# A change to a kernel

A Trainium2 kernel in raw Bass. Each change is traced through the code before it is run; then its result is given, and at the end why.

## The inputs

From the reference program:

~~~python
kernel_name = 'mk_flamingo_gated_d1_seqx_r2_0bf9e9'
~~~

The reference program's inputs, by name, type and shape:

~~~text
x: float32 [16, 256, 1024]
ctx_512: float32 [16, 256, 256]
g_xattn: float32 [1]
g_ffn: float32 [1]
L0_ffn_w_cls: float32 [64, 1024]
L0_ffn_bias: float32 [64]
L0_ffn_w_gate_up: float32 [32, 1024, 1024]
L0_ffn_w_down: float32 [32, 512, 1024]
~~~

## The kernel

This version passes the check below. Parts that the changes do not touch are left out, as marked.

~~~python
from contextlib import ExitStack
import concourse.bass as bass
from concourse import mybir
F32 = mybir.dt.float32
F16 = mybir.dt.float16
I32 = mybir.dt.int32
U32 = mybir.dt.uint32
ALU = mybir.AluOpType
ACT = mybir.ActivationFunctionType
AXX = mybir.AxisListType.X
P = 128
D = 32
# ... lines 13 to 16 left out
T2 = S // P
H = NH * D
KB = H // P
NROUTED = 32
NALL = 64
TOPK = 8
CAP = 512
CT = CAP // P
# ... lines 25 to 35 left out
NO_SLOT = float(1 << 20)
# ... lines 37 to 44 left out
LATE_BATCHES = 4
class Tally:
    def __init__(self, engine, sem, base=0):
        self.engine, self.sem, self.base, self.n = engine, sem, base, 0
    def add(self, instruction):
        instruction.then_inc(self.sem, 1)
        self.n += 1
        return self.base + self.n
    def wait(self, value=None):
        self.engine.wait_ge(self.sem, self.base + self.n if value is None else value)
    def close(self, steps):
        assert self.n == steps, (self.n, steps)
def gated_block_kernel(nc, x, ctx_512, g_xattn, g_ffn, w_cls, bias, w_gate_up, w_down, out, nb=16, ne=NROUTED):
    ntok = nb * S
    nq = ne + 1
    cut = nb - LATE_BATCHES
# ... lines 61 to 67 left out
    lists = nc.dram_tensor("lists", [(NROUTED + 1) * CAP, 2], I32).ap()
# ... lines 69 to 71 left out
    with ExitStack() as whole:
        stack = [whole]
        def sb(name, shape, dt=F32):
            return stack[-1].enter_context(nc.sbuf_tensor(name, shape, dt))
        def sem(name):
            return whole.enter_context(nc.semaphore(name))
        psum = whole.enter_context(nc.psum_tensor("psum", [P, 8, 512], F32))
        ident = sb("ident", [P, P], F16)
        spare = sb("spare", [P, 5])
        filled = sb("filled", [1, NROUTED + 1], I32)
        before_cut = sb("before_cut", [1, 1])
        nothing = sb("nothing", [P, 1])
        xgt = sb("xgt", [P, 2, KB, CAP], F16)
# ... lines 85 to 126 left out
        iota_e = sb("iota_e", [P, NROUTED])
        slot0 = sb("slot0", [P, NROUTED])
        token = sb("token", [P, T2, TOPK])
# ... lines 130 to 137 left out
        top = sb("top", [P, T2, TOPK])
        topi = sb("topi", [P, T2, TOPK], U32)
        topf = sb("topf", [P, T2, TOPK])
        left = sb("left", [P, T2, NALL])
        mask = sb("mask", [P, T2, NALL], F16)
# ... lines 143 to 147 left out
        wtree = sb("wtree", [P, 2 * T2, NROUTED // 2])
        wpair = sb("wpair", [P, T2, 2])
        wroot = sb("wroot", [P, T2, 1])
        coef = sb("coef", [P, T2, NROUTED])
        pos = sb("pos", [P, T2, NROUTED])
        place = sb("place", [P, T2, NROUTED])
        carry = sb("carry", [P, NROUTED])
        hot = sb("hot", [P, T2, TOPK, NROUTED])
        pick = sb("pick", [P, 2, T2, TOPK, NROUTED])
# ... lines 157 to 165 stand in the diff
        stack.pop()
        first.close()
        xg = sb("xg", [P, CT, 2, H], F16)
        wraw = sb("wraw", [P, CHUNKS, 2048])
        wgu = sb("wgu", [P, FB, 2, 2, HALF], F16)
        sg = sb("sg", [P, 2, CAP])
        a32 = sb("a32", [P, 2, CAP])
        sb("gap_a", [P, 512])
        apair = sb("apair", [P, 2, FB, CAP], F16)
        sb("gap_b", [P, 1024])
        wdn = sb("wdn", [P, 2, 2, 2048], F16)
        ys = sb("ys", [P, 2, CT, H])
# ... lines 178 to 186 left out
        ps_g16 = [psum[:, 6, :].bitcast(F16), psum[:, 7, :].bitcast(F16)]
# ... lines 188 to 196 left out
        lists_out = [sem("lists_out0"), sem("lists_out1")]
# ... lines 198 to 201 left out
        first_in = [sem(f"first_in{c}") for c in range(CT)]
        filled_set = sem("filled_set")
# ... lines 204 to 227 left out
        x2_ready = sem("x2_ready")
        xhi_ready = sem("xhi_ready")
        xs_ready = sem("xs_ready")
        lneg_ready, lexp_ready = sem("lneg_ready"), sem("lexp_ready")
# ... lines 232 to 239 stand in the diff
        gu_full = sem("gu_full")
        sg_ready, a32_ready = sem("sg_ready"), sem("a32_ready")
        ahi_ready, alo_ready = sem("ahi_ready"), sem("alo_ready")
        y_full, y_free = sem("y_full"), sem("y_free")
        def on(b, lag):
            return not isinstance(b, int) or 0 <= b + lag < nb
        def at_step(b, n):
            return isinstance(b, int) and b == n
# ... lines 248 to 250 left out
        def nth_fill(step, name):
            if isinstance(step, int):
                return sum(len(fills_of(i)) for i in range(-2, step)) + fills_of(step).index(name) + 1
# ... lines 254 to 266 left out
        def x_bank(name, b):
            n = nth_fill(b, name) if isinstance(b, int) else nth_fill(2, name)
            return n % 2
        def before(name, b):
            if isinstance(b, int):
# ... lines 272 to 277 left out
        def nth_norm1(b):
            return 2 * b - 2 + (max(0, 3 - b) if isinstance(b, int) else 0)
        def nth_norm2(b):
            return 2 * b + 5 - (max(0, b + 4 - nb) if isinstance(b, int) else 0)
# ... lines 282 to 287 left out
                step(2 * i + lead + 1, 0)
            for b in range(nb - 3, nb + 3):
                step(b, b % 2)
        def early(b):
# ... lines 292 to 299 stand in the diff
            step(0, 0, False)
            step(1, 1, False)
            trips = (nq - 4) // 2
            with eng.Fori(0, trips) as i:
                step(2 * i + 2, 0, False)
                step(2 * i + 3, 1, False)
# ... lines 306 to 312 stand in the diff
        block = whole.enter_context(nc.Block())
        @block.sync
        def _(sp):
# ... lines 316 to 325 left out
            def load_c(b):
                if not is_first(b):
                    sp.wait_ge(kd_ready, b)
                sp.dma_start(cx[:], c_v[b].rearrange("p t (k d) -> p t k d", d=D)).then_inc(cx_in, 16)
            def q_high_rows(b, par, hf):
                for name in (f"Q{2 * hf}", f"Q{2 * hf + 1}"):
                    sp.wait_ge(*q_taken(b, name))
                for c in range(1 if is_first(b) else 2):
# ... lines 334 to 347 left out
            def load_v(b, par):
                if not (isinstance(b, int) and b < 2):
# ... lines 350 to 353 left out
            def maxima_rows(b, par, hf):
# ... lines 355 to 357 left out
                for part in range(2):
                    sp.dma_start(qs[96 + part:97 + part, par, hs:hs + NH // 2, :],
                                 mrow[16 * part:16 * part + 16, hf, :]).then_inc(mrow_in[hf], 16)
# ... lines 361 to 383 left out
            def step(b, par):
                if at_step(b, nb - 1):
                    for half_out in lists_out:
                        sp.wait_ge(half_out, 8 * T2 * TOPK * cut)
# ... lines 388 to 424 left out
                if on(b, 2):
# ... lines 426 to 429 left out
                    elif not at_step(b, -1):
# ... lines 431 to 440 left out
            def weights(e, i):
                if not is_first(e):
# ... lines 443 to 446 left out
                if i < FB:
                    for h in range(2):
                        sp.dma_start(wraw[:, i, h * HALF:(h + 1) * HALF].rearrange("p (k f) -> p k f", k=KB),
# ... lines 450 to 454 left out
            def get_gslots(e, par):
                if isinstance(e, int) and e == 2:
                    first_wait(sp)
                elif not (isinstance(e, int) and e < 2):
                    sp.wait_ge(gathered, 16 * CT * (e - 2))
# ... lines 460 to 462 left out
                step(b, b % 2)
            def step2(e, par, last):
                if is_first(e):
# ... lines 466 to 477 stand in the diff
                    for i in (0, 1, 2):
                        weights(e + 1, i)
                if not isinstance(e, int) or e + 2 < nq:
                    get_gslots(e + 2, par)
                if not last:
# ... lines 483 to 485 left out
            sp.wait_ge(added, 16 * CT * nq)
        @block.gpsimd
        def _(pool):
            def const(ins):
                ins.then_inc(pool_order, 1)
                pool_n[0] += 1
                pool.wait_ge(pool_order, pool_n[0])
            pool_n = [0]
            const(pool.iota(empty[:], pattern=[[0, (NROUTED + 1) * CT], [0, 2]], base=int(NO_SLOT), channel_multiplier=0))
            pool.memset(ident[:], 0.0).then_inc(consts, 1)
            pool.wait_ge(consts, 1)
            const(pool.affine_select(out=ident[:], in_=ident[:], compare_op=ALU.not_equal, fill=1.0, base=0,
                                     pattern=[[-1, P]], channel_multiplier=1))
            const(pool.memset(ones[:], 1.0))
            const(pool.memset(identf[:], 0.0))
            const(pool.affine_select(out=identf[:], in_=identf[:], compare_op=ALU.not_equal, fill=1.0, base=0,
                                     pattern=[[-1, P]], channel_multiplier=1))
            const(pool.memset(vf[:, :, :, :, D:], 1.0))
            const(pool.affine_select(out=tri[:], in_=ones[:], compare_op=ALU.is_gt, fill=0.0, base=0,
# ... lines 505 to 513 stand in the diff
            const(pool.memset(spare[:, 3:4], 0.0))
            const(pool.memset(carry[:], 0.0))
            const(pool.memset(kd[:, :, :, 96:], 0.0))
            const(pool.memset(kd[:, :, :, 96:98], M_SCALE))
            pool.memset(half[:], -0.5).then_inc(consts, 1)
            pool.wait_ge(consts, 2)
            chain = const
# ... lines 521 to 527 left out
            def low_q(b, k):
                taken, n = q_taken(b, f"Q{k}")
                pool.wait_ge(taken, n)
                pool.tensor_tensor(ql[:, k // 2, 2 * (k % 2):2 * (k % 2) + 2], qf[:, k % 2],
                                   qh[:, k // 2, 2 * (k % 2):2 * (k % 2) + 2], ALU.subtract).then_inc(qlo_ready, 1)
            def max_pairs(b, hf):
# ... lines 534 to 536 left out
                chain(pool.tensor_scalar(mneg[:], mx[:, :, hf * 16:hf * 16 + 16], -1.0 / M_SCALE, None, ALU.mult))
                chain(pool.tensor_copy(mpair[:, hf, :, 0, :], mneg[:]))
                pool.tensor_tensor(mpair[:, hf, :, 1, :], mneg[:], mpair[:, hf, :, 0, :], ALU.subtract).then_inc(mpair_ready, 1)
            def factors(b):
# ... lines 541 to 543 left out
                chain(pool.tensor_tensor(wsel[:], score[:], mask[:], ALU.mult))
# ... lines 545 to 552 left out
                chain(pool.tensor_tensor(wrec[:], wroot[:], wroot[:], ALU.mult))
                chain(pool.tensor_tensor(wzero[:], wpair[:, :, 1:2], wrec[:], ALU.mult))
                chain(pool.tensor_scalar(wzero[:], wzero[:], ROUTE_SCALE, 1.0, ALU.mult, ALU.add))
                chain(pool.tensor_tensor(wfac[:], wzero[:], wrec[:], ALU.mult))
                chain(pool.tensor_tensor(wfac[:, :, 0], wfac[:, :, 0], tg_ff[:].to_broadcast([P, T2]), ALU.mult))
                chain(pool.tensor_tensor(coef[:], wsel[:, :, 0:NROUTED], wfac[:].to_broadcast([P, T2, NROUTED]), ALU.mult))
            def picks(b, part):
                sums = pick[:].rearrange("p w t k e -> p (w t k) e")
                picked_t = picked[:].rearrange("p w n -> p (w n)").unsqueeze(2)
                if part == 0:
                    pool.wait_ge(list_ready, b + 1)
                    for w, src in ((0, place), (1, coef)):
                        chain(pool.tensor_tensor(pick[:, w], hot[:], src[:].unsqueeze(2).to_broadcast([P, T2, TOPK, NROUTED]),
                                                 ALU.mult))
# ... lines 567 to 570 left out
            def entries(b, par):
                if b > 1:
                    pool.wait_ge(lists_out[par], 8 * T2 * TOPK * (b - par))
                pool.tensor_scalar(dest[:, par], picked[:, 0], NO_SLOT, None, ALU.add).then_inc(pool_order, 1)
                pool.tensor_copy(entry[:, par, :, 1].bitcast(F32), picked[:, 1]).then_inc(pool_order, 1)
                pool_n[0] += 2
                chain(pool.tensor_copy(entry[:, par, :, 0], token[:].rearrange("p t k -> p (t k)")))
                pool.tensor_scalar(token[:], token[:], float(S), None, ALU.add).then_inc(entry_ready, 1)
            def scatter(b, par, first, last, after=None):
                if b == 0 and first == 0:
                    pool.wait_ge(lists_set, 16)
                pool.wait_ge(entry_ready, b + 1)
                if after is not None:
                    pool.wait_ge(v_full, after)
                for n in range(first, last):
                    pool.indirect_dma_start(
# ... lines 587 to 599 stand in the diff
                pool.wait_ge(xg_clear, 1)
                chain(pool.tensor_tensor(spare[:, 2:3], spare[:, 3:4], spare[:, 3:4], ALU.mult))
                gather_rows(0, 0)
            def gather_rows(e, par):
                rows = cut * S if is_first(e) else ntok
                for c in range(CT):
                    pool.indirect_dma_start(
                        out=xg[:, c].rearrange("p a h -> p (a h)"), out_offset=None, in_=pairs[0:rows],
                        in_offset=bass.IndirectOffsetOnAxis(ap=gslots[:, par, c, 0:1].bitcast(U32), axis=0),
# ... lines 609 to 614 stand in the diff
                        picks(b - 3, 0)
                    if kv == 0 and on(b, 2):
                        norm1(b + 2)
                    if kv == 0 and on(b, 0):
                        max_pairs(b, 1)
                    if kv == 0 and on(b, -3) and not early(b):
                        picks(b - 3, 1)
                    if kv == 1 and at_step(b, nb - 1):
# ... lines 623 to 628 stand in the diff
                        norm2(b - 1)
                    if kv == 5 and on(b, 1):
                        max_pairs(b + 1, 0)
                    if kv in Q_SLOT and on(b, 2):
# ... lines 633 to 650 stand in the diff
                        low_q(b + 2, 3)
            for b in range(-2, nb + 3):
                step(b, b % 2)
            n0 = pool_n[0]
            def carry_wait(n):
                pool.wait_ge(pool_order, n0 + n)
                pool.tensor_tensor(spare[:, 2:3], spare[:, 3:4], spare[:, 3:4], ALU.mult).then_inc(pool_order, 1)
            pool.wait_ge(pairs_out, 16 * nb)
            pool.wait_ge(x2_out, 16 * nb)
            def gather(e, par):
                pool.wait_ge(gslots_in[par], 8 * e + 16 if par == 0 else 8 * (e + 1))
                pool.wait_ge(gt_full, 8 * e)
                carry_wait(0 if isinstance(e, int) and e == 1 else (CT + 1) * (e - 2) + 1)
                gather_rows(e, par)
            def add(e, par, last):
                pool.wait_ge(slots_in[par], 8 * e + 16 if par == 0 else 8 * (e + 1))
                if not is_first(e):
                    pool.wait_ge(added, 16 * CT * e)
                for i, c in enumerate(BLOCK_ORDER):
                    pool.wait_ge(y_free, 8 * e + 2 * (i + 1) + Y_FREE)
                    carry_wait((CT + 1) * e + i + 2 - (max(0, e + 3 - nq) if isinstance(e, int) else 0))
                    pool.indirect_dma_start(
                        out=o_rows, out_offset=bass.IndirectOffsetOnAxis(ap=slots[:, par, c, 0:1].bitcast(U32), axis=0),
                        in_=ys[:, par, c, :], in_offset=None, bounds_check=ntok - 1, oob_is_err=False,
                        compute_op=ALU.add).then_inc(added, 16)
            def step2(e, par, last):
# ... lines 677 to 685 stand in the diff
            pool.wait_ge(added, 16 * CT * nq)
        @block.scalar
        def _(act):
            act.wait_ge(consts, 2)
            act.activation(nothing[:], ident[:, 0:1], ACT.Copy).then_inc(y_free, Y_FREE)
            def constants():
                act.wait_ge(small_in, 64)
                act.activation(tgate[:], gates[:], ACT.Tanh).then_inc(setup_act, 1)
                act.activation(wcpair[:, 0, :], wcraw, ACT.Copy, scale=W_SCALE).then_inc(setup_act, 1)
# ... lines 695 to 700 left out
            def norm_q(b, t):
                if t == 0:
                    act.wait_ge(nmr_ready, nth_norm1(b))
                    if not is_first(b):
# ... lines 705 to 707 left out
            def hi_k(b, c):
                if c == 0:
                    act.wait_ge(cx_in, 16 * (b + 1))
                    if not is_first(b):
                        act.wait_ge(k_in[1], 32 * b)
                act.activation(kd[:, :, :, c * D:(c + 1) * D], cx[:], ACT.Copy, scale=C_SCALE).then_inc(khi_ready, 1)
            def hi_x(b, t, c):
                if t == 0 and c == 0:
                    act.wait_ge(nmr_ready, nth_norm2(b))
                    if not is_first(b):
# ... lines 718 to 722 left out
            def q_stack(b, k):
# ... lines 724 to 731 left out
                act.activation(qf[:, k % 2], rows, ACT.Copy).then_inc(x_free[x], 1)
            def m_rows(b, hf):
# ... lines 734 to 737 left out
                act.activation(mrow[:, hf, :], ps_x16[x][0:32, 0:S], ACT.Copy).then_inc(x_free[x], 1)
# ... lines 739 to 743 left out
            def exps(b, kv, tt):
# ... lines 745 to 747 left out
                for pr in range(2):
                    act.wait_ge(t_full, 32 * b + 4 * kv + 2 * tt + pr + 1)
                    act.activation(prob[:, u, 512 * pr:512 * pr + 512], ps_t[:, pr], ACT.Exp,
                                   scale=1.0 / (XS_SCALE * C_SCALE * float(D) ** 0.5)).then_inc(t_free, 1)
            def take_heads(b, kv):
# ... lines 753 to 756 left out
                act.activation(ot[:, kv % 2], ps_v, ACT.Copy).then_inc(v_free, 1)
# ... lines 758 to 764 left out
            def dn_hi(e, n2):
                act.wait_ge(w_in[FB + n2], 32 * (e + 1))
                if not is_first(e):
                    act.wait_ge(y_full, 8 * e)
                act.activation(wdn[:, n2, 0], wraw[:, FB + n2], ACT.Copy, scale=W_SCALE).then_inc(wdn_hi, 1)
# ... lines 770 to 774 left out
            def act_hi(e, j):
# ... lines 776 to 779 left out
                act.activation(apair[:, 0, j], a32[:, j % 2], ACT.Copy).then_inc(ahi_ready, 1)
            def y_out(e, par, i, n2):
                c = BLOCK_ORDER[i]
                act.wait_ge(y_full, 8 * e + 2 * i + n2 + 1)
                if not (isinstance(e, int) and e < 2) and i == 0 and n2 == 0:
                    act.wait_ge(added, 16 * CT * (e - 1))
                act.activation(ys[:, par, c, n2 * 512:(n2 + 1) * 512], psum[:, Y_BANK[i] + n2, :], ACT.Copy,
                               scale=slots[:, par, c, 1:2].bitcast(F32)).then_inc(y_free, 1)
            def step(b, par):
                for kv in range(KV):
# ... lines 790 to 840 left out
                        hi_x(b - 1, 1, 0)
                    if kv == 7 and on(b, 2):
                        q_stack(b + 2, 3)
# ... lines 844 to 855 stand in the diff
                    for half_out in lists_out:
                        act.wait_ge(half_out, 8 * T2 * TOPK * nb)
                act.dma_start(slots[:, par], lists_v[e]).then_inc(slots_in[par], 16)
            def step2(e, par, last):
                if is_first(e):
# ... lines 861 to 874 left out
                act.wait_ge(slots_in[par], 8 * e + 16 if par == 0 else 8 * (e + 1))
                if is_first(e):
                    act.wait_ge(x2_out, 16 * nb)
# ... lines 878 to 889 stand in the diff
                        gu_hi(e + 1, 1, i)
                if not last:
                    if not is_first(e):
# ... lines 893 to 897 left out
        def _(dve):
            setup = Tally(dve, dve_order)
            def link(ins, tally):
                tally.add(ins)
                tally.wait()
            dve.wait_ge(consts, 2)
            dve.memset(spare[:, 0:1], 0.0).then_inc(a32_ready, FREE)
            dve.memset(spare[:, 1:2], 0.0).then_inc(gt_free, FREE)
            def constants():
                dve.wait_ge(setup_act, 2)
                dve.tensor_copy(tg_at[:], tgate[:, 0:1]).then_inc(setup_dve, 1)
                dve.tensor_scalar(tg_ff[:], tgate[:, 1:2], ROUTE_SCALE / (A_SCALE * W_SCALE), None, ALU.mult).then_inc(setup_dve, 1)
                dve.scalar_tensor_tensor(out=wcpair[:, 1, :], in0=wcraw, scalar=W_SCALE, in1=wcpair[:, 0, :],
                                         op0=ALU.mult, op1=ALU.subtract).then_inc(setup_dve, 1)
            def router_rows():
                for u in range(2):
                    dve.wait_ge(wc_t, u + 1)
                    dve.tensor_copy(wc[:, :, u, :], ps_w16[:, 0:KB * NALL].rearrange("p (k e) -> p k e", k=KB)).then_inc(setup_dve, 1)
# ... lines 916 to 921 left out
            def norm_var(which, tally):
                tally.wait()
# ... lines 924 to 926 left out
                tally.wait()
                scale = XS_SCALE ** -2
                dve.tensor_scalar(veps[:, which], mv[:, which, :, 1], scale, LN_EPS * scale, ALU.mult, ALU.add).then_inc(var_ready, 1)
            def norm_shift(which, n):
                dve.wait_ge(rstd_ready, n)
                dve.scalar_tensor_tensor(out=nmr[:, which], in0=mv[:, which, :, 0], scalar=-1.0, in1=rstd[:, which],
                                         op0=ALU.mult, op1=ALU.mult).then_inc(nmr_ready, 1)
# ... lines 934 to 936 left out
            def low_k(b):
                dve.wait_ge(khi_ready, 2 * b + 2)
                dve.scalar_tensor_tensor(out=kd[:, :, :, D:2 * D].rearrange("p t k d -> p (t k) d"),
                                         in0=cx[:].rearrange("p t k d -> p (t k) d"), scalar=C_SCALE,
                                         in1=kd[:, :, :, 0:D].rearrange("p t k d -> p (t k) d"),
                                         op0=ALU.mult, op1=ALU.subtract).then_inc(kd_ready, 1)
# ... lines 943 to 951 left out
            def heads_out(b, kv, tally):
                dve.wait_ge(o_full, 8 * b + kv + 1)
                link(dve.reciprocal(recip[:], ps_o[:, :, :, D]), tally)
                dve.tensor_tensor(at[:, :, G * kv:G * kv + G, :], ps_o[:, :, :, 0:D],
                                  recip[:].unsqueeze(3).to_broadcast([P, T2, G, D]), ALU.mult).then_inc(o_free, 1)
            def residual(b, tally):
# ... lines 958 to 962 left out
                dve.scalar_tensor_tensor(out=x2[:].rearrange("p t h -> p (t h)"), in0=at[:].rearrange("p t h d -> p (t h d)"),
                                         scalar=tg_at[:], in1=xr[:].rearrange("p t h -> p (t h)"),
                                         op0=ALU.mult, op1=ALU.add).then_inc(x2_ready, 1)
# ... lines 966 to 968 left out
            def low_x(b, t):
                dve.wait_ge(xhi_ready, 4 * b + 2 * t + 2)
                dve.tensor_tensor(xs[:, t, 1], xn[:, t], xs[:, t, 0], ALU.subtract).then_inc(xs_ready, 1)
            def bc(ap, shape):
                return ap.to_broadcast(shape)
            def router_a(b, tally):
# ... lines 975 to 980 left out
                dve.tensor_scalar(lneg[:], lmax[:], -1.0 / (XS_SCALE * W_SCALE), None, ALU.mult).then_inc(lneg_ready, 1)
            def router_b(b, tally):
# ... lines 983 to 992 left out
                tally.wait()
            def router_i(b, tally):
                if not is_first(b):
                    dve.wait_ge(entry_ready, b)
                tally.wait()
# ... lines 998 to 1001 left out
                tally.wait()
                dve.tensor_tensor(mask[:], left[:], biased[:], ALU.not_equal).then_inc(mask_ready, 1)
                tally.add(dve.tensor_copy(topf[:], topi[:]))
            def router_w(b, tally):
                dve.wait_ge(mask_ready, b + 1)
                tally.wait()
                link(dve.tensor_tensor(wsel[:], score[:], mask[:], ALU.mult), tally)
                tally.add(dve.tensor_reduce(wsum[:, :, 0], wsel[:], AXX, ALU.add))
                tally.add(dve.tensor_reduce(wzero[:, :, 0], wsel[:, :, NROUTED:], AXX, ALU.add))
                tally.wait()
                link(dve.tensor_scalar(wsum[:], wsum[:], ROUTE_EPS, None, ALU.add), tally)
                link(dve.reciprocal(wrec[:], wsum[:]), tally)
                link(dve.tensor_tensor(wzero[:], wzero[:], wrec[:], ALU.mult), tally)
                link(dve.tensor_scalar(wzero[:], wzero[:], ROUTE_SCALE, 1.0, ALU.mult, ALU.add), tally)
                link(dve.scalar_tensor_tensor(out=wfac[:, :, 0], in0=wzero[:, :, 0], scalar=tg_ff[:], in1=wrec[:, :, 0],
                                              op0=ALU.mult, op1=ALU.mult), tally)
                link(dve.tensor_tensor(coef[:], wsel[:, :, 0:NROUTED], bc(wfac[:], [P, T2, NROUTED]), ALU.mult), tally)
            def positions(b, tally):
                x = x_bank("C", step_r(b, "C"))
                dve.wait_ge(x_full, of_r(b, "C"))
                px = ps_x[x][:, 0:3 * NROUTED].rearrange("p (t e) -> p t e", t=3)
                link(dve.tensor_tensor(pos[:], px[:, 0:2], bc(carry[:].unsqueeze(1), [P, T2, NROUTED]), ALU.add), tally)
                dve.tensor_tensor(carry[:], px[:, 2], carry[:], ALU.add).then_inc(x_free[x], 1)
                tally.wait()
                link(dve.tensor_tensor(place[:], pos[:], bc(slot0[:].unsqueeze(1), [P, T2, NROUTED]), ALU.add), tally)
                link(dve.scalar_tensor_tensor(out=place[:], in0=pos[:], scalar=float(CAP), in1=place[:],
                                              op0=ALU.is_lt, op1=ALU.mult), tally)
                dve.tensor_tensor(hot[:].rearrange("p t k e -> p (t k) e"),
                                  bc(iota_e[:].unsqueeze(1), [P, T2 * TOPK, NROUTED]),
                                  bc(topf[:].rearrange("p t k -> p (t k)").unsqueeze(2), [P, T2 * TOPK, NROUTED]),
# ... lines 1032 to 1053 stand in the diff
                    dve.wait_ge(entry_ready, b)
                for w, src in ((0, place), (1, coef)):
                    for t in range(T2):
                        tally.add(dve.tensor_tensor(pick[:, w, t], hot[:, t], bc(src[:, t].unsqueeze(1), [P, TOPK, NROUTED]), ALU.mult))
            def entries_b(b, par, tally):
                tally.wait()
                link(dve.tensor_reduce(picked[:], pick[:].rearrange("p w t k e -> p w (t k) e"), AXX, ALU.add), tally)
                if not (isinstance(b, int) and b < 2):
                    dve.wait_ge(lists_out[par], 8 * T2 * TOPK * (b - par))
                tally.add(dve.tensor_scalar(dest[:, par], picked[:, 0], NO_SLOT, None, ALU.add))
                tally.add(dve.tensor_copy(entry[:, par, :, 1].bitcast(F32), picked[:, 1]))
                link(dve.tensor_copy(entry[:, par, :, 0], token[:].rearrange("p t k -> p (t k)")), tally)
                dve.tensor_scalar(token[:], token[:], float(S), None, ALU.add).then_inc(entry_ready, 1)
                dve.wait_ge(entry_ready, b + 1)
            N_A, N_OUT, N_R1, N_R2, N_W, N_R3 = 7, 1, 7, 26, 9, 8
# ... lines 1069 to 1075 stand in the diff
                return orders(3) + own(3) * (b - 3)
            def gu_lo(e, j, h):
                dve.wait_ge(wgu_hi, 2 * FB * e + 2 * j + h + 1)
                dve.scalar_tensor_tensor(out=wgu[:, j, h, 1], in0=wraw[:, j, h * HALF:(h + 1) * HALF], scalar=W_SCALE,
                                         in1=wgu[:, j, h, 0], op0=ALU.mult, op1=ALU.subtract).then_inc(wgu_lo, 1)
            def dn_lo(e, n2):
                dve.wait_ge(wdn_hi, 2 * e + n2 + 1)
                dve.scalar_tensor_tensor(out=wdn[:, n2, 1], in0=wraw[:, FB + n2], scalar=W_SCALE, in1=wdn[:, n2, 0],
                                         op0=ALU.mult, op1=ALU.subtract).then_inc(wdn_lo, 1)
            def take_t(e, u):
                c, part = u // 2, u % 2
                dve.wait_ge(gt_full, 8 * e + u + 1)
                dve.tensor_copy(xgt[:, part, :, c * P:(c + 1) * P],
                                (ps_early16 if is_first(e) else ps_g16)[u % 2].rearrange("p (k t) -> p k t", k=KB)).then_inc(gt_free, 1)
            def gate_up(e, j):
# ... lines 1091 to 1093 left out
                if not (isinstance(n, int) and n < 2):
                    dve.wait_ge(alo_ready, n - 1)
                dve.scalar_tensor_tensor(out=a32[:, j % 2], in0=ps_gu[:, j % 2, 1],
                                         scalar=A_SCALE / (XS_SCALE * W_SCALE), in1=sg[:, j % 2],
                                         op0=ALU.mult, op1=ALU.mult).then_inc(a32_ready, 1)
            def act_lo(e, j):
                n = FB * e + j
                dve.wait_ge(ahi_ready, n + 1)
                dve.tensor_tensor(apair[:, 1, j], a32[:, j % 2], apair[:, 0, j], ALU.subtract).then_inc(alo_ready, 1)
            def step(b, par):
# ... lines 1104 to 1109 left out
                for kv in range(KV):
                    scored(kv, 0)
                    if kv == 0 and early(b) and on(b, -3):
# ... lines 1113 to 1128 left out
                    if kv == 7 and at_step(b, nb):
                        low_x(b - 1, 1)
                        gu_lo(0, 1, 1)
                        router_w(b - 2, tally)
                        gate_up(0, 0)
                        gu_lo(0, 2, 0)
                        act_lo(0, 0)
                    if kv == 7 and at_step(b, nb + 1):
# ... lines 1137 to 1144 stand in the diff
                    if kv < 3 and on(b, -1):
                        heads_out(b - 1, kv + KV - 3, tally)
                    if kv >= 3 and on(b, 0):
                        heads_out(b, kv - 3, tally)
# ... lines 1149 to 1159 left out
                    if kv == 1 and at_step(b, nb):
                        gu_lo(0, 0, 0)
# ... lines 1162 to 1164 left out
                    if kv == 2 and at_step(b, nb):
                        gu_lo(0, 0, 1)
# ... lines 1167 to 1172 left out
                    if kv == 5 and at_step(b, nb):
                        gu_lo(0, 1, 0)
                    if kv == 6 and on(b, -1) or kv == 7 and on(b, -1) and not at_step(b, nb):
                        low_x(b - 1, kv - 6)
                    if 3 <= kv < 7 and at_step(b, nb - 1):
                        take_t(0, 2 * (kv - 3))
                        take_t(0, 2 * (kv - 3) + 1)
                    if kv == 2 and at_step(b, nb + 1):
                        gu_lo(0, 2, 1)
                        gate_up(0, 1)
                        act_lo(0, 1)
                    if kv == 6 and at_step(b, nb + 1):
                        gu_lo(0, 3, 0)
                        gu_lo(0, 3, 1)
# ... lines 1187 to 1194 stand in the diff
                    dn_lo(0, 1)
                else:
                    gate_up(e, 0)
                    gu_lo(e, 3, 0)
                    act_lo(e, 0)
                    gu_lo(e, 3, 1)
                    for j in (1, 2):
                        gate_up(e, j)
                        act_lo(e, j)
                        dn_lo(e, j - 1)
                gate_up(e, 3)
                act_lo(e, 3)
# ... lines 1207 to 1212 stand in the diff
                    take_t(e + 1, 1)
                    gu_lo(e + 1, 0, 0)
                    take_t(e + 1, 2)
                    gu_lo(e + 1, 0, 1)
                    take_t(e + 1, 3)
                    gu_lo(e + 1, 1, 0)
                    take_t(e + 1, 4)
                    take_t(e + 1, 5)
                    gu_lo(e + 1, 1, 1)
                    take_t(e + 1, 6)
                    take_t(e + 1, 7)
                    gu_lo(e + 1, 2, 0)
                    gu_lo(e + 1, 2, 1)
            loops2(dve, step2)
        @block.tensor
        def _(pe):
            pe.wait_ge(consts, 2)
            def router_rows():
                pe.wait_ge(setup_act, 2)
                pe.wait_ge(setup_dve, 3)
                for u in range(2):
                    if u:
                        pe.wait_ge(setup_dve, 4)
                    for k in range(KB):
                        mm = pe.transpose(ps_w16[:, k * NALL:(k + 1) * NALL], wcpair[:, u, k * P:(k + 1) * P], ident[0:NALL, 0:NALL])
                    mm.then_inc(wc_t, 1)
            def take_bank(name, b):
                n = before(name, b)
                if not (isinstance(n, int) and n == 0):
# ... lines 1242 to 1319 left out
            def counts(b):
                pe.wait_ge(mask_ready, b + 1)
                take_bank("C", b + 2)
                px = ps_x[x_bank("C", b + 2)]
                m0, m1 = mask[:, 0, 0:NROUTED], mask[:, 1, 0:NROUTED]
                n = NROUTED
                pe.matmul(px[:, 0:n], tri[:], m0, start=True, stop=True)
                pe.matmul(px[:, n:2 * n], ones[:], m0, start=True, stop=False)
                pe.matmul(px[:, n:2 * n], tri[:], m1, start=False, stop=True)
                pe.matmul(px[:, 2 * n:3 * n], ones[:], m0, start=True, stop=False)
                pe.matmul(px[:, 2 * n:3 * n], ones[:], m1, start=False, stop=True).then_inc(x_full, 1)
            def t_rows(e, u, skipped=0):
                c, part = u // 2, u % 2
                if is_first(e):
                    if u == 0:
                        pe.wait_ge(s_free, 32 * nb)
                    pe.wait_ge(first_in[c], 16)
                elif u == 0:
                    pe.wait_ge(gathered, 16 * CT * e)
                pe.wait_ge(gt_free, 8 * e + u - 1 + FREE)
                for k in range(KB):
                    mm = pe.transpose((ps_early16 if is_first(e) else ps_g16)[u % 2][:, k * P:(k + 1) * P], xg[:, c, part, k * P:(k + 1) * P], ident[:])
                mm.then_inc(gt_full, 1 + 2 * skipped)
            def step(b, par):
# ... lines 1344 to 1353 left out
                for kv in range(KV):
# ... lines 1355 to 1376 left out
                    if kv == 6 and on(b, -2) and not early(b):
                        counts(b - 2)
# ... lines 1379 to 1384 left out
                    if 3 <= kv < 7 and at_step(b, nb - 1):
                        t_rows(0, 2 * (kv - 3))
                        t_rows(0, 2 * (kv - 3) + 1)
            TERMS = ((0, 0), (0, 1), (1, 0))
            def up_half(n, s, w, nt, h):
                pe.wait_ge(wgu_lo, 2 * n + h + 1)
                for k in range(KB):
                    for a, c in TERMS:
                        mm = pe.matmul(ps_gu[:, s, h, 0:nt * P], w[:, a, k, :], xgt[:, c, k, 0:nt * P],
                                       start=(k == 0 and (a, c) == (0, 0)), stop=(k == KB - 1 and a == 1))
                mm.then_inc(gu_full, 1)
            def up(e, n, s, j, nt):
                pe.wait_ge(gt_free, 8 * e + 2 * nt + FREE)
                pe.wait_ge(a32_ready, n - 1 + FREE)
                pe.wait_ge(y_free, 8 * e - 4 + 2 * s + Y_FREE)
                for h in range(2):
                    up_half(n, s, wgu[:, bass.ds(j, 1), h].rearrange("p j a (k f) -> p (j a) k f", k=KB), nt, h)
            def up_first(j, nt):
                pe.wait_ge(gt_free, 2 * nt + FREE)
# ... lines 1404 to 1414 stand in the diff
                w = wdn[:, n2].rearrange("p a (k h) -> p a k h", k=FB)
                for a, o in ((0, 0), (1, 0), (0, 1)):
                    mm = pe.matmul(psum[:, Y_BANK[i] + n2, :], apair[:, o, k, c * P:(c + 1) * P], w[:, a, k, :],
                                   start=(k == 0 and (a, o) == (0, 0)), stop=(k == FB - 1 and o == 1))
                return mm
            def down(e, c, skipped):
                i = BLOCK_ORDER.index(c)
# ... lines 1422 to 1425 left out
                for ks in (range(FB - 1), range(FB - 1, FB)):
                    for n2 in range(2):
                        if FB - 1 in ks:
                            pe.wait_ge(alo_ready, FB * e + FB)
                        elif i == 0:
                            pe.wait_ge(y_free, 8 * e + n2 - 1 + Y_FREE)
                        for k in ks:
                            mm = down_part(c, n2, k)
                        if FB - 1 in ks:
                            mm.then_inc(y_full, 1 + 2 * skipped * n2)
            def products(e, nt):
                if is_first(e):
# ... lines 1438 to 1446 left out
                for c in range(1, nt):
                    down(e, c, CT - nt if c == nt - 1 else 0)
                if nt == 1:
                    pe.wait_ge(y_free, 8 * e + Y_FREE)
# ... lines 1451 to 1466 stand in the diff
                    mm = down_part(0, 1, k)
                    if k == 0 and e is not None and nt <= 2:
                        mm.then_inc(gt_full, 4)
                    if k + 4 < 2 * nt:
                        t_rows(e, k + 4, CT - nt if k + 5 == 2 * nt else 0)
                mm.then_inc(y_full, 1)
            def body(e, nt):
                if not is_first(e):
                    opening(e, nt)
                products(e, nt)
            def step2(e, last):
                n = pe.value_load(filled[0:1, bass.ds(e, 1)], min_val=0, max_val=ntok)
# ... lines 1479 to 1488 left out
                closing(e, last)
            loops(pe, step, mybir.EngineType.PE)
            pe.wait_ge(t_free, 32 * nb)
            pe.wait_ge(filled_set, 1)
            step2(0, False)
            pe.wait_ge(filled_set, 3)
            with nc.Fori(1, nq - 1, engines=[mybir.EngineType.PE], hint_back_edge=True) as e:
                step2(e, False)
            step2(nq - 1, True)
# ... lines 1498 to 1517 left out
~~~

## The check

Each version is built for the chip and then run in the instruction-level simulator with its race detector on. The run must end, and the outputs must be finite and agree with the reference within bounds. A version can fail by a data race, a semaphore race, a deadlock, NaN or inf, wrong values, a read of memory that it has not written, or a refusal by the build. The simulator fills memory that was never written with NaN and refuses most reads of bytes that still belong to an earlier tile.

## Change 1, to the kernel above

~~~diff
--- before.py
+++ after.py
@@ -157,9 +157,6 @@
         picked = sb("picked", [P, 2, T2 * TOPK])
         dest = sb("dest", [P, 2, T2 * TOPK], I32)
         entry = sb("entry", [P, 2, T2 * TOPK, 2], I32)
-        spot0 = sb("spot0", [P, 2, T2])
-        dest0 = sb("dest0", [P, 2, T2], I32)
-        entry0 = sb("entry0", [P, 2, T2, 2], I32)
         wcraw = at[0:NALL, 0].rearrange("p h d -> p (h d)")
         wcpair = prob[0:NALL, 0, :].bitcast(F16).rearrange("p (u h) -> p u h", u=2)
         empty = sb("empty", [P, (NROUTED + 1) * CT, 2], I32)
@@ -232,8 +229,6 @@
         mask_ready = sem("mask_ready")
         entry_ready = sem("entry_ready")
         list_ready = sem("list_ready")
-        first_ready = sem("first_ready")
-        first_out = sem("first_out")
         wgu_hi, wgu_lo = sem("wgu_hi"), sem("wgu_lo")
         wdn_hi, wdn_lo = sem("wdn_hi"), sem("wdn_lo")
         gt_full, gt_free = sem("gt_full"), sem("gt_free")
@@ -292,8 +287,6 @@
             return isinstance(b, int) and b >= nb
         def on_pool(b):
             return not (isinstance(b, int) and b >= nb - 3)
-        def apart(b):
-            return isinstance(b, int) and b >= nb - 2
         def is_first(b):
             return isinstance(b, int) and b == 0
         def loops2(eng, step):
@@ -306,7 +299,7 @@
             for e in range(2 * trips + 2, nq):
                 step(e, e % 2, e == nq - 1)
         def weights_of(e):
-            return 0 if is_first(e) else e - 1
+            return 0 if isinstance(e, int) and e in (0, nq - 1) else e
         def first_wait(eng):
             for c in range(CT):
                 eng.wait_ge(first_in[c], 16)
@@ -466,12 +459,9 @@
                     for i in range(CHUNKS):
                         weights(1, i)
                     for half_out in lists_out:
-                        sp.wait_ge(half_out, 8 * T2 * TOPK * (nb - 2))
-                    sp.wait_ge(first_out, 2 * 16 * T2)
+                        sp.wait_ge(half_out, 8 * T2 * TOPK * nb)
                     get_gslots(1, 1)
                     sp.dma_start(slots[:, 1], lists_v[1]).then_inc(slots_in[1], 16)
-                    for half_out in lists_out:
-                        sp.wait_ge(half_out, 8 * T2 * TOPK * nb)
                     get_gslots(2, 0)
                     return
                 if not last:
@@ -505,9 +495,8 @@
                                      pattern=[[1, P]], channel_multiplier=-1))
             const(pool.iota(iota_e[:], pattern=[[1, NROUTED]], base=0, channel_multiplier=0,
                             allow_small_or_imprecise_dtypes=True))
-            const(pool.iota(slot0[:], pattern=[[CAP, NROUTED]], base=CAP - int(NO_SLOT), channel_multiplier=0,
+            const(pool.iota(slot0[:], pattern=[[CAP, NROUTED]], base=-int(NO_SLOT), channel_multiplier=0,
                             allow_small_or_imprecise_dtypes=True))
-            const(pool.memset(slot0[:, 0:1], -NO_SLOT))
             const(pool.iota(token[:], pattern=[[P, T2], [0, TOPK]], base=0, channel_multiplier=1,
                             allow_small_or_imprecise_dtypes=True))
             const(pool.memset(half[:], -0.5))
@@ -587,13 +576,6 @@
                         out=lists, out_offset=bass.IndirectOffsetOnAxis(ap=dest[:, par, n:n + 1].bitcast(U32), axis=0),
                         in_=entry[:, par, n, :], in_offset=None, bounds_check=(NROUTED + 1) * CAP - 1,
                         oob_is_err=False).then_inc(lists_out[par], 16)
-            def scatter_first(b):
-                pool.wait_ge(first_ready, b - nb + 3)
-                for t in range(T2):
-                    pool.indirect_dma_start(
-                        out=lists, out_offset=bass.IndirectOffsetOnAxis(ap=dest0[:, b % 2, t:t + 1].bitcast(U32), axis=0),
-                        in_=entry0[:, b % 2, t, :], in_offset=None, bounds_check=(NROUTED + 1) * CAP - 1,
-                        oob_is_err=False).then_inc(first_out, 16)
             def gather_first():
                 pool.wait_ge(gslots_in[0], 16)
                 pool.wait_ge(pairs_out, 16 * cut)
@@ -609,6 +591,7 @@
                         bounds_check=rows - 1, oob_is_err=False).then_inc(first_in[c] if is_first(e) else gathered, 16)
             SHARE = (0, 0, 3, 3, 2, 3, 1, 2)
             LATE = (0, 0, 3, 3, 3, 3, 4, 0)
+            LAST = (0, 0, 0, 2, 2, 3, 3, 0)
             def step(b, par):
                 for kv in range(KV):
                     if kv == 0 and on(b, -3) and not early(b):
@@ -623,6 +606,8 @@
                         gather_first()
                     elif kv == 1 and on(b, -4) and not early(b):
                         scatter(b - 4, par, 14, 16, 8 * b + kv - 2)
+                    if kv < 2 and at_step(b, nb):
+                        scatter(b - 4, par, 10 + 3 * kv, 13 + 3 * kv, 8 * b + kv - 2)
                     if kv == 1 and on(b, -3) and not early(b):
                         entries(b - 3, 1 - par)
                     if kv == (3 if early(b) or at_step(b, nb - 1) else 4) and on(b, -1):
@@ -633,18 +618,12 @@
                         low_q(b + 2, Q_SLOT[kv])
                     if kv == 6 and on(b, -2) and on_pool(b - 2):
                         factors(b - 2)
-                    if at_step(b, nb):
-                        if kv in (2, 3):
-                            scatter(b - 3, 1 - par, 9 * (kv - 2), 9 if kv == 2 else T2 * TOPK)
-                    elif at_step(b, nb + 1):
-                        if kv == 3:
-                            scatter_first(b - 3)
-                            scatter(b - 3, 1 - par, 0, 12)
-                    elif early(b):
-                        if kv == 3:
-                            scatter_first(b - 3)
-                    elif kv >= 2 and on(b, -3):
-                        share = LATE if at_step(b, nb - 1) or at_step(b, nb - 2) else SHARE
+                    if at_step(b, nb) and kv in (2, 3):
+                        scatter(b - 3, 1 - par, 5 * (kv - 2), 5 if kv == 2 else T2 * TOPK)
+                    elif early(b) and kv == 3:
+                        scatter(b - 3, 1 - par, 0, T2 * TOPK)
+                    elif not early(b) and kv >= 2 and on(b, -3):
+                        share = LAST if at_step(b, nb - 1) else LATE if at_step(b, nb - 2) else SHARE
                         first = sum(share[:kv])
                         scatter(b - 3, 1 - par, first, first + share[kv], 8 * b + kv - 2)
                     if kv == 7 and on(b, 2):
@@ -677,9 +656,7 @@
                 if not isinstance(e, int) or e + 2 < nq:
                     gather(e + 2, par)
                 add(e, par, last)
-            scatter(nb - 2, nb % 2, 12, T2 * TOPK)
             gather(1, 1)
-            scatter(nb - 1, 1 - nb % 2, 0, T2 * TOPK)
             for half_out in lists_out:
                 pool.wait_ge(half_out, 8 * T2 * TOPK * nb)
             loops2(pool, step2)
@@ -844,12 +821,6 @@
                     if kv == 7 and at_step(b, -2):
                         first_q_rows(1)
             loops(act, step, mybir.EngineType.Activation)
-            TAKES = ((0, 0), (0, 1), (1, 1), (2, 1))
-            def take_second(u):
-                c, part = u // 2, u % 2
-                act.wait_ge(gt_full, 8 + u + 1)
-                act.activation(xgt[:, part, :, c * P:(c + 1) * P],
-                               ps_g16[u % 2].rearrange("p (k t) -> p k t", k=KB), ACT.Copy).then_inc(gt_free, 1)
             def get_slots(e, par):
                 act.wait_ge(added, 16 * CT * (e - 1))
                 if isinstance(e, int) and e == 2:
@@ -878,12 +849,7 @@
                     act.wait_ge(pairs_out, 16 * nb)
                 for i in range(CT):
                     for n2 in range(2):
-                        if is_first(e) and (i, n2) == (CT - 1, 1):
-                            for u in range(4, 8):
-                                take_second(u)
                         y_out(e, par, i, n2)
-                        if is_first(e) and (i, n2) in TAKES:
-                            take_second(TAKES.index((i, n2)))
                         if i == 0 and not last:
                             gu_hi(e + 1, 0, n2)
                     if i < 2 and not last:
@@ -1032,22 +998,12 @@
                                   ALU.is_equal).then_inc(list_ready, 1)
                 if isinstance(b, int) and b == cut - 1:
                     dve.wait_ge(x_free[x], before("C", step_r(b, "C")) + 1)
-                    tally.add(dve.tensor_scalar(slot0[:, 0:1], carry[:, 0:1], -1.0, float(CAP) - NO_SLOT, ALU.mult, ALU.add))
+                    tally.add(dve.tensor_scalar(slot0[:, 0:1], carry[:, 0:1], -1.0, float(NROUTED * CAP) - NO_SLOT, ALU.mult, ALU.add))
                     tally.add(dve.tensor_scalar(before_cut[:], carry[0:1, 0:1], float(CAP), None, ALU.min))
                     dve.tensor_copy(filled[:, 0:1], carry[0:1, 0:1]).then_inc(filled_set, 1)
                     tally.wait()
-            def first_entries(b, tally):
-                dve.wait_ge(list_ready, b + 1)
-                tally.wait()
-                link(dve.tensor_tensor(spot0[:, b % 2], place[:, :, 0], mask[:, :, 0], ALU.mult), tally)
-                tally.add(dve.tensor_scalar(dest0[:, b % 2], spot0[:, b % 2], NO_SLOT, None, ALU.add))
-                tally.add(dve.tensor_copy(entry0[:, b % 2, :, 1].bitcast(F32), coef[:, :, 0]))
-                link(dve.tensor_copy(entry0[:, b % 2, :, 0], token[:, :, 0]), tally)
-                dve.memset(place[:, :, 0:1], 0.0).then_inc(first_ready, 1)
             def entries_a(b, tally):
                 dve.wait_ge(list_ready, b + 1)
-                if apart(b):
-                    dve.wait_ge(first_ready, b - nb + 3)
                 if not on_pool(b - 1):
                     tally.wait()
                 else:
@@ -1069,7 +1025,7 @@
             def own(b):
                 return (N_A * on(b, 2) + N_OUT * (3 * on(b, -1) + 5 * on(b, 0))
                         + N_R1 * on(b, -1) + (N_R2 - N_W * on_pool(b - 2)) * on(b, -2) + N_R3 * (on(b, -3) and early(b))
-                        + 4 * (on(b, -2) and apart(b - 2)) + 2 * at_step(b, cut + 1))
+                        + 2 * at_step(b, cut + 1))
             def orders(b):
                 if isinstance(b, int):
                     return sum(own(i) for i in range(-2, b))
@@ -1137,8 +1093,6 @@
                         gate_up(0, 2)
                     if kv == 7 and on(b, -2):
                         positions(b - 2, tally)
-                        if apart(b - 2):
-                            first_entries(b - 2, tally)
                     if kv == 7 and at_step(b, nb + 1):
                         act_lo(0, 2)
                     scored(kv, 1)
@@ -1187,8 +1141,8 @@
                 tally.close(own(b))
             loops(dve, step, mybir.EngineType.DVE)
             dve.wait_ge(x_free[x_bank("C", nb + 1)], before("C", nb + 1) + 1)
-            dve.tensor_copy(filled[:, 2:], carry[0:1, 1:]).then_inc(filled_set, 1)
-            dve.tensor_scalar(filled[:, 1:2], carry[0:1, 0:1], float(CAP), before_cut[:], ALU.min, ALU.subtract).then_inc(filled_set, 1)
+            dve.tensor_copy(filled[:, 1:NROUTED], carry[0:1, 1:]).then_inc(filled_set, 1)
+            dve.tensor_scalar(filled[:, NROUTED:], carry[0:1, 0:1], float(CAP), before_cut[:], ALU.min, ALU.subtract).then_inc(filled_set, 1)
             def step2(e, par, last):
                 if is_first(e):
                     dn_lo(0, 0)
@@ -1207,6 +1161,8 @@
                 if is_first(e):
                     for h in range(6):
                         gu_lo(1, h // 2, h % 2)
+                    for u in range(8):
+                        take_t(1, u)
                     return
                 if not last:
                     take_t(e + 1, 0)
@@ -1404,11 +1360,11 @@
                 pe.wait_ge(a32_ready, j - 1 + FREE)
                 for h in range(2):
                     up_half(j, j % 2, wgu[:, j, h].rearrange("p a (k f) -> p a k f", k=KB), nt, h)
+                    if (j, h) == (0, 1):
+                        counts(nb - 2)
                     if (j, h) == (1, 0):
-                        counts(nb - 2)
-                    if (j, h) == (1, 1):
                         logits(nb - 1)
-                    if (j, h) == (2, 1):
+                    if (j, h) == (2, 0):
                         counts(nb - 1)
             def down_part(c, n2, k):
                 i = BLOCK_ORDER.index(c)
@@ -1451,16 +1407,19 @@
                     pe.matmul(psum[:, Y_BANK[0] + 1, 0:1], ident[:], ident[:, 0:1], start=True, stop=True).then_inc(y_full, 2 * (CT - 1))
             def closing(e, last):
                 pe.wait_ge(wdn_lo, 2 * e + 2)
-                if not last:
+                if not last and not is_first(e):
                     for u in (0, 1):
                         t_rows(e + 1, u)
                 pe.wait_ge(y_free, 8 * e + 1 + Y_FREE)
                 for k in range(FB):
                     pe.wait_ge(alo_ready, FB * e + k + 1)
                     mm = down_part(0, 0, k)
-                    if not last and k < 2:
+                    if not last and not is_first(e) and k < 2:
                         t_rows(e + 1, 2 + k)
                 mm.then_inc(y_full, 1)
+                if is_first(e):
+                    for u in range(4):
+                        t_rows(1, u)
             def opening(e, nt):
                 pe.wait_ge(y_free, 8 * ((nq if e is None else e) - 1) + 2 + Y_FREE)
                 for k in range(FB):
~~~

### Trace

1. Hunks in order.
 - SBUF: `spot0`, `dest0`, `entry0` go; space shrinks.
 - Semaphores `first_ready`, `first_out` go, and `apart` goes.
 - `weights_of`: 0 for e = 0 and nq-1, else e.
 - SP: `get_gslots(1, 1)` and the `slots[:, 1]` load wait for the full `lists_out`.
 - `slot0` base loses one CAP; its memset goes.
 - Pool: `scatter_first` goes; `LAST` is added; the tail scatters move into steps nb-1 to nb+2.
 - ACT: `take_second` (eight copies from `ps_g16` into `xgt`, each `gt_free` +1) goes.
 - DVE: `slot0[:, 0:1]` after the cut points at list 32; `first_entries` and its 4 tally units go; `filled` columns move; `take_t(1, u)`, u = 0..7, is added after six `gu_lo(1, ..)`.
 - PE: `counts` and `logits` move one half earlier; for e = 0 `closing` issues `t_rows(1, 0..3)` after `down_part(0, 0, k)`.

2. List layout. `place = pos + slot0`, with `slot0[e] = 512 e - 2^20`. Expert 5 lands at 2560, list 5. After the cut, expert 0 gets `-carry + 32*512 - 2^20`, so list 32, rows 16384 to 16895; `lists` has 33*512 = 16896 rows. `filled[:, 1:32]` takes 31 values from `carry[0:1, 1:]`, also 31, and `filled[:, 32:]` takes the rest of expert 0. `filled_set` still reaches 3 before PE reads e >= 1. Weights: the loop has e up to 29 and `weights_of(30)` is 30; static `weights_of(32)` is 0. Every list has its own expert.

3. Are all scatters issued exactly once, with nb = 16? Batch 11 at step 14 uses LATE: 3+3+3+3+4 = 16. Batch 12 at step 15 uses LAST: 2+2+3+3 = 10, then 10..13 and 13..16 at step 16, kv 0 and 1, parity 0, which is 12 % 2. Batch 13 gets 0..5 and 5..16. Batches 14 and 15 go whole at steps 17 and 18. Each parity ends at 8 batches * 256 = 2048 = 8*16*16, what the full wait asks.

4. Can batch 12's increments on `lists_out[0]` satisfy the wait meant for batch 10? `entries(12)` on Pool waits `lists_out[0] >= 128*12` = 1536, the full count of batches 0, 2 .. 10, before any batch 12 scatter. Completions of 12 cannot stand in. For batch 14 DVE waits 128*14 = 1792, which needs all of batch 12; the last of those are issued at step 16 without depending on batch 14.

5. Tally: `first_entries` had link, add, add, link = 4, and `own` drops exactly 4. The waits on `first_ready` go together with the memset of `place` that raised it. Consistent.

6. Moved `counts(14)`: after half (0, 1) it waits `mask_ready >= 15`. The printed DVE order has `gate_up(0, 0)` at step nb, kv 7, then `positions(14)`; `gate_up` needs only the half already issued. `counts(15)` between (2, 0) and (2, 1) precedes what `gate_up(0, 2)` needs, and that precedes `positions(15)`. The call sites of `router_i` are left out, so its exact position is not checked here.

7. The replacement of `take_second`. Who frees `ps_g16` for `t_rows(1, u)`? PE waits `gt_free >= 8 + u - 1 + FREE`. The initial memset gives FREE and `take_t(0, 0..7)` gives 8. So u = 0 asks 7+FREE and u = 1 asks 8+FREE: both pass once gathered. u = 2 asks 9+FREE, which needs `take_t(1, 0)`. That wait stands in `closing(0)`, in front of `opening(1, nt)` on the PE queue.

8. What stands in front of `take_t(1, 0)` on DVE? `for h in range(6): gu_lo(1, h // 2, h % 2)`. Its last two are `gu_lo(1, 2, 0)` and `gu_lo(1, 2, 1)`, waiting `wgu_hi >= 8+4+0+1 = 13` and 14.

9. Where does ACT raise `wgu_hi` to 13? In step2(0) the printed loop has `gu_hi(1, 0, 0)`, `gu_hi(1, 0, 1)`, `gu_hi(1, 1, 0)`, `gu_hi(1, 1, 1)`: counts 9, 10, 11, 12. The loop body has nothing else; `if not last:` follows at once, with its remaining lines left out. Since `wgu_hi` counts in the order j, h, the j = 2 halves must follow j = 1, hence follow the whole `i` loop. The ordinary DVE branch agrees: `gu_lo(e + 1, 2, 0)` stands after `take_t(e + 1, 7)`.

10. What must ACT pass to leave that loop? `y_out(0, par, 3, 1)` waits `y_full >= 0 + 6 + 1 + 1 = 8`. The three `down` calls give 6 (the skipped cases add up to 6 too), and `closing(0)` gives 7. The eighth comes from `mm.then_inc(y_full, 1)` at the end of `opening(1, nt)`.

11. Does a small nt break the ring? With nt = 1 or 2 `opening` issues no `t_rows`, but `closing(0)` issues u = 0..3 whatever nt is, and u = 2 is already stuck. Is an increment of `gt_free` available elsewhere? The removed ACT copies were that source, and the old code ran takes 4..7 right before `y_out` (3, 1). Printed sources now are only the memset and `take_t`.

12. The ring: PE at `t_rows(1, 2)` waits for `take_t(1, 0)`; DVE at `gu_lo(1, 2, 0)` waits for `wgu_hi` 13; ACT at `y_out(0, .., 3, 1)` waits for `y_full` 8; PE would give it only after `t_rows(1, 2)`. The Trainium skill's overview page says each engine has its own instruction stream and they meet through semaphores only. Its TensorE page lets that engine pull only weight loads ahead; matmuls stay in program order, so `opening` cannot overtake the stuck transposes. VectorE and ScalarE queues are strict FIFO.

13. Other effects of the hunk: `xgt` for e = 1 would be written by DVE after `gate_up(0, 3)` had consumed gate/up products that read `xgt`, so ordering there looks sound, but it is never reached.

14. Weighing: list layout, scatter counts and tally all close. The three-engine ring needs no particular timing. What remains open is the left-out ACT tail, which would have to convert j = 2 before the last `y_out`, against the count order. Forecast: the run stops in the transition from expert 0 to expert 1 with PE, ACT and DVE waiting on each other.

Verdict before the run: it deadlocks (chance of passing: 12 in 100).

### Result

The version deadlocked.

~~~text
DeadlockException: Deadlock detected!
simulate(): machine quiescent with 48 timeline(s) still parked — deadlock:
  core 0 I-1029: parked on SemWait { wait: SyncWait { sync_type: semaphore, id: 171, ant_name: Some("wgu_lo"), wait_mode: sem_ge_imm, wait_value: Some(14), wait_reg: None }, receive_overhead_ns: 0 }
  core 0 I-12824: parked on SemWait { wait: SyncWait { sync_type: semaphore, id: 175, ant_name: Some("gt_free"), wait_mode: sem_ge_imm, wait_value: Some(11), wait_reg: None }, receive_overhead_ns: 29 }
~~~

## Trying a fix

Steps 7 to 12 found it. `gt_free` 11 fits PE at `t_rows(1, 2)`, awaiting `take_t(1, 0)`; `wgu_lo` 14 is the unreached `gu_lo(1, 2, 1)`, its waiter likely SP's `weights(2, 2)`. The message is cut. The takes must precede the j = 2 conversions.

~~~diff
--- before.py
+++ after.py
@@ -1160,8 +1160,10 @@
                 act_lo(e, 3)
                 if is_first(e):
-                    for h in range(6):
+                    for h in range(4):
                         gu_lo(1, h // 2, h % 2)
                     for u in range(8):
                         take_t(1, u)
+                    for h in range(2):
+                        gu_lo(1, 2, h)
                     return
                 if not last:
~~~

The first four `gu_lo` need `wgu_hi` 12, which ACT reaches before `y_out` (3, 1). The takes then free the banks, so PE finishes `opening` and gives `y_full` 8, and ACT can convert j = 2. For small nt, `closing` and `opening` still raise `gt_full` by 8. No count or space changes. The risk is a left-out wait, or a race or wrong value later that the deadlock hid; that seems modest. Chance of passing: 85 in 100.

The patched version passed the check.

The run confirms the reordering; it was not run on a chip. The patch cures the ring and keeps the change, DVE takes included. Of the eight takes, the ring needs at most u = 0..4 ahead of `gu_lo(1, 2, 0)`. The matmul that gives `y_full` 8 stands behind `t_rows(1, 6)`, which waits for `gt_free` 13+FREE, and in front of `t_rows(1, 7)`; the last three takes follow the ordinary branch's order. Naming SP's `weights(2, 2)` rested on left-out lines, and the run does not test it. Matching `gt_free` 11 to `t_rows(1, 2)` takes FREE as 2, whose definition is left out too.

## Why change 1 failed

The rule is that a wait in an in-order queue holds back every release behind it. It comes from the code's waits, with matmul order and strict FIFO from the Trainium skill's TensorE page.

The passing kernel has the same six `gu_lo` calls, but there ACT's `take_second` supplied the `gt_free` increments before that last `y_out`, so no release stood behind the j = 2 conversions. A chip would hang too (not run).

The trace in hindsight. The forecast was right, and by the right cause. Steps 7 to 12 decided it. The trace did not name the `wgu_lo` wait, which follows from the ring. Steps 9 and 14 left the unprinted ACT tail open; the deadlock and the patched version, which only moves the two j = 2 calls, settle that those conversions come after the last `y_out`. Step 6 left the position of `router_i` open; the patched version passes with the same `counts` and `logits` placement, so the check found no fault there.

To carry over. When copies that free a bank move from one in-order engine to another, list the waits now standing in front of them on the new queue, and trace whether any of those depends on the engine that needs the freed bank.
